# First loop trip peeled on four engines, with the waits that are trivial for block 0 made conditional

A Trainium2 kernel in raw Bass, reviewed for correctness before it was run.

## The reference

~~~python
import numpy as np
import jax
import jax.numpy as jnp
def _softmax(x, axis=-1):
    return jax.nn.softmax(x, axis=axis)
def _gelu(x):
    return jax.nn.gelu(x, approximate=True)
def _silu(x):
    return jax.nn.silu(x)
def _sigmoid(x):
    return jax.nn.sigmoid(x)
def _layernorm(x, axis=-1, eps=1e-05):
    m = jnp.mean(x, axis=axis, keepdims=True)
    v = jnp.var(x, axis=axis, keepdims=True)
    return (x - m) / jnp.sqrt(v + eps)
def _scatter_add(tgt, idx, src, axis=0):
    return tgt.at[idx].add(src)
def _segment_sum(src, seg, n):
    return jax.ops.segment_sum(src, seg, n)
kernel_name = 'mk_adaln_d1_jaxref_r8_6a9619'
def setup_inputs(seed: int=0):
    np.random.seed(seed)
    _w = jnp.asarray
    def _L0_attn_setup():
        import jax, jax.numpy as jnp
        import numpy as np
        EPS = 1.1920929e-07
        def _rms(x):
            return x * jax.lax.rsqrt(jnp.mean(x * x, axis=-1, keepdims=True) + EPS)
        key = jax.random.key(seed)
        k0, k1, k2, k3 = jax.random.split(key, 4)
        B, S, D, DFF = (4, 256, 256, 1024)
        x = jax.random.normal(k0, (B, S, D), dtype=jnp.float32)
        w_qkv = jax.random.normal(k1, (3 * D, D), dtype=jnp.float32) * 0.02
        w_swiglu = jax.random.normal(k2, (2 * DFF, D), dtype=jnp.float32) * 0.02
        w_out = jax.random.normal(k3, (D, DFF), dtype=jnp.float32) * 0.02
        return {'x': x, 'w_qkv': w_qkv, 'w_swiglu': w_swiglu, 'w_out': w_out}
    _L0_attn_in = _L0_attn_setup()
    def _L0_ffn_setup():
        import jax, jax.numpy as jnp
        import numpy as np
        DIM_IN = 256
        DIM_HIDDEN = 1024
        key = jax.random.key(seed)
        k_x, k_g, k_u, k_d = jax.random.split(key, 4)
        s_in = 1.0 / np.sqrt(DIM_IN)
        s_hid = 1.0 / np.sqrt(DIM_HIDDEN)
        x = jax.random.normal(k_x, (4, 256, DIM_IN), dtype=jnp.float32)
        w_gate = jax.random.uniform(k_g, (DIM_HIDDEN, DIM_IN), jnp.float32, -s_in, s_in)
        w_up = jax.random.uniform(k_u, (DIM_HIDDEN, DIM_IN), jnp.float32, -s_in, s_in)
        w_down = jax.random.uniform(k_d, (DIM_IN, DIM_HIDDEN), jnp.float32, -s_hid, s_hid)
        return {'x': x, 'w_gate': w_gate, 'w_up': w_up, 'w_down': w_down}
    _L0_ffn_in = _L0_ffn_setup()
    _L0_c = _w((lambda *s: np.random.randn(*s).astype(np.float32) * 0.05)(16, 256))
    _L0_wmod = _w((lambda *s: np.random.randn(*s).astype(np.float32) * 0.05)(256, 6 * 256) * 256 ** (-0.5))
    _d = {'L0_attn_x': _L0_attn_in['x'], 'L0_attn_w_qkv': _L0_attn_in['w_qkv'], 'L0_attn_w_swiglu': _L0_attn_in['w_swiglu'], 'L0_attn_w_out': _L0_attn_in['w_out'], 'L0_ffn_w_gate': _L0_ffn_in['w_gate'], 'L0_ffn_w_up': _L0_ffn_in['w_up'], 'L0_ffn_w_down': _L0_ffn_in['w_down'], 'L0_c': _L0_c, 'L0_wmod': _L0_wmod}
    _x0 = _d['L0_attn_x']
    _d['L0_attn_x'] = jax.random.normal(jax.random.fold_in(jax.random.key(seed), 1), (16, 256, 256), dtype=_x0.dtype)
    del _x0
    return _d
def reference(L0_attn_x, L0_attn_w_qkv, L0_attn_w_swiglu, L0_attn_w_out, L0_ffn_w_gate, L0_ffn_w_up, L0_ffn_w_down, L0_c, L0_wmod):
    def _L0_attn_ref(x, w_qkv, w_swiglu, w_out):
        import jax, jax.numpy as jnp
        import numpy as np
        EPS = 1.1920929e-07
        def _rms(x):
            return x * jax.lax.rsqrt(jnp.mean(x * x, axis=-1, keepdims=True) + EPS)
        qkv = _rms(x) @ w_qkv.T
        q, k, v = jnp.split(qkv, 3, axis=-1)
        q = _rms(q)
        k = _rms(k)
        w = jnp.exp(k)
        kv_cum = jnp.cumsum(w * v, axis=1)
        w_cum = jnp.cumsum(w, axis=1)
        y = jax.nn.sigmoid(q) * (kv_cum / (w_cum + 1e-06))
        uv = y @ w_swiglu.T
        u, g = jnp.split(uv, 2, axis=-1)
        return x + u * jax.nn.silu(g) @ w_out.T
    def _L0_ffn_ref(x, w_gate, w_up, w_down):
        import jax, jax.numpy as jnp
        import numpy as np
        DIM_IN = 256
        DIM_HIDDEN = 1024
        gate = jnp.einsum('bsd,hd->bsh', x, w_gate)
        up = jnp.einsum('bsd,hd->bsh', x, w_up)
        gated = jax.nn.silu(gate) * up
        return jnp.einsum('bsh,dh->bsd', gated, w_down)
    x = L0_attn_x
    mod = (_silu(L0_c) @ L0_wmod).reshape(L0_c.shape[0], 6, 1, -1)
    sa, ca, ga, sb, cb, gb = (mod[:, 0], mod[:, 1], mod[:, 2], mod[:, 3], mod[:, 4], mod[:, 5])
    ga = (2 * (ga >= 0) - 1) * jnp.maximum(jnp.abs(ga), 0.25)
    gb = (2 * (gb >= 0) - 1) * jnp.maximum(jnp.abs(gb), 0.25)
    h = _layernorm(x, axis=-1) * (1 + ca) + sa
    x = x + ga * _L0_attn_ref(h, L0_attn_w_qkv, L0_attn_w_swiglu, L0_attn_w_out)
    h = _layernorm(x, axis=-1) * (1 + cb) + sb
    x = x + gb * _L0_ffn_ref(h, L0_ffn_w_gate, L0_ffn_w_up, L0_ffn_w_down)
    return x
_drawn_inputs = setup_inputs
def setup_inputs(seed=0):
    import zlib
    import numpy as np
    out = dict(_drawn_inputs(seed))
    spreads = {}
    factors = {'L0_attn_w_qkv': 8.0,
     'L0_attn_w_swiglu': 8.0,
     'L0_attn_w_out': 8.0,
     'L0_ffn_w_gate': 5.331,
     'L0_ffn_w_up': 5.071,
     'L0_ffn_w_down': 5.069}
    for name, (base, spread) in spreads.items():
        noise = np.random.default_rng([zlib.crc32(name.encode()), seed]).standard_normal(out[name].shape)
        drawn = base * np.exp(spread * noise) if base else spread * noise
        out[name] = jnp.asarray(drawn.astype(out[name].dtype))
    for name, factor in factors.items():
        out[name] = (out[name] * factor).astype(out[name].dtype)
    return out
~~~

## The kernel before

This version passed the check below.

Parts that the change does not touch are left out, as marked.

~~~python
from contextlib import ExitStack
import concourse.bass as bass
from concourse import mybir
P = 128
F32 = mybir.dt.float32
F32R = mybir.dt.float32r
ACT = mybir.ActivationFunctionType
ALU = mybir.AluOpType
NBATCH, SEQ, D, HID = 16, 256, 256, 1024
BPB = 2
TOK = BPB * SEQ
NBLK = NBATCH // BPB
TILES = TOK // P
TPB = SEQ // P
KD = D // P
HT = HID // P
PAIRS = 2 * HT
EPS_LN = 1e-5
EPS_RMS = 1.1920929e-07
EPS_DEN = 1e-6
QKV0 = 0
SW0 = QKV0 + KD * 3 * D
# ... lines 23 to 25 left out
WCOLS = DN0 + HT * D
CH = 512
NCH = WCOLS // CH
NST = 3
NAB = 4
NACT = 2
def chunks_to(col):
    return -(-col // CH)
def adaln_kernel(nc, x_dram, xT_dram, w_dram, cT_dram, wmod_dram, out_dram):
    rows_dram = nc.dram_tensor("mod_rows", (2, NBATCH, 2 * D), F32).ap()
    x_blk = x_dram.rearrange("(i b) (t p) d -> i p (b t) d", b=BPB, p=P)
    with ExitStack() as ctx:
        def sb(name, shape, dt=F32):
            return ctx.enter_context(nc.sbuf_tensor(name, shape, dt))
        def sem(name):
            return ctx.enter_context(nc.semaphore(name))
# ... lines 42 to 88 left out
        bank = [ctx.enter_context(nc.psum_tensor(f"bank{k}", [P, 512], F32)) for k in range(8)]
# ... lines 90 to 100 left out
        rows2_loaded = sem("rows2_loaded")
        out_stored = sem("out_stored")
        stats_seen = sem("stats_seen")
        cst_made = sem("cst_made")
# ... lines 105 to 128 left out
        qk_out = sem("qk_out")
        v_out = sem("v_out")
        sq_done = sem("sq_done")
        arg_ready = sem("arg_ready")
# ... lines 133 to 141 left out
        cum_used = sem("cum_used")
        y_ready = sem("y_ready")
        yT_ps = sem("yT_ps")
        yThi_ready = sem("yThi_ready")
        yTlo_ready = sem("yTlo_ready")
        pair_ps = sem("pair_ps")
        th_ready = sem("th_ready")
        tg_done = sem("tg_done")
        a_ready = sem("a_ready")
        ahi_ready = sem("ahi_ready")
        alo_ready = sem("alo_ready")
        acc_done = sem("acc_done")
        x1_ready = sem("x1_ready")
        x1_ps = sem("x1_ps")
        bn2_done = sem("bn2_done")
        mv2_done = sem("mv2_done")
        var2_ready = sem("var2_ready")
        rstd2_ready = sem("rstd2_ready")
        h2_part = sem("h2_part")
        h2_done = sem("h2_done")
        h2T_ps = sem("h2T_ps")
        h2Thi_ready = sem("h2Thi_ready")
        h2Tlo_ready = sem("h2Tlo_ready")
        out_ready = sem("out_ready")
        def by_feat(b):
            return b[:, :].rearrange("p (f t) -> p f t", f=KD)
        def by_tile(b):
            return b[:, :].rearrange("p (t d) -> p t d", t=TPB)
        def cols(e):
            return slice(e * SEQ, (e + 1) * SEQ)
        block = ctx.enter_context(nc.Block())
        @block.sync
        def _(sp):
            def load_chunk(c):
                if c >= NST:
                    sp.wait_ge(whi_ready, c - NST + 1)
                    sp.wait_ge(wlo_ready, c - NST + 1)
                sp.dma_start(stage[:, c % NST, :], w_dram[:, c * CH:(c + 1) * CH]).then_inc(st_loaded[c % NST], 16)
            def load_x(n):
                sp.dma_start(x_sb[:, :, :], x_blk[n]).then_inc(x_loaded, 16)
            def load_xT(n):
                sp.dma_start(base[:, n % 2, :, :], xT_dram[n]).then_inc(xT_loaded, 16)
            def load_rows(which, n, loaded):
                src = rows_dram[which, bass.ds(n * BPB, BPB), :] if not isinstance(n, int) \
                    else rows_dram[which, n * BPB:(n + 1) * BPB, :]
                sp.dma_start(rows[:, :, :], src.partition_broadcast(P)).then_inc(loaded, 16)
            def body(i, more):
                n = i + 1
                if n_is_block(n):
                    sp.wait_ge(h2_done, TILES * i)
                    load_rows(0, n, rows1_loaded)
                if not isinstance(i, int) or i > 0:
                    store(i - 1)
                if n_is_block(n):
                    sp.wait_ge(h_done, TILES * (n + 1))
                load_rows(1, i, rows2_loaded)
                if more:
                    load_x(i + 2)
                    sp.wait_ge(x1_ready, 4 * i + 4)
                    load_xT(i + 2)
            def n_is_block(n):
                return not isinstance(n, int) or n < NBLK
            def store(i):
                sp.wait_ge(out_ready, 4 * i + 4)
                sp.dma_start(out_dram[i], x1T[:, :, :]).then_inc(out_stored, 16)
            sp.dma_start(c_sb[:, :, :], cT_dram).then_inc(c_loaded, 16)
            sp.dma_start(tok[:, :, :].rearrange("p t d -> p (t d)"), wmod_dram).then_inc(wmod_loaded, 16)
            load_x(0)
            for c in range(NST):
                load_chunk(c)
            load_xT(0)
            sp.wait_ge(rows_stored, 16)
            load_rows(0, 0, rows1_loaded)
            for c in range(NST, NCH):
                load_chunk(c)
                if c == 11:
                    sp.wait_ge(h_done, TILES)
                    load_x(1)
                    load_xT(1)
            sp.wait_ge(rows_stored, 32)
            body(0, True)
            with sp.Fori(1, NBLK - 2) as i:
                body(i, True)
            body(NBLK - 2, False)
            body(NBLK - 1, False)
            store(NBLK - 1)
            sp.wait_ge(out_stored, 16 * NBLK)
        @block.gpsimd
        def _(pool):
            def inv_sqrt(out, arg, n, ready):
                pool.tensor_tensor(out, arg, neg_half[:, 0:n], ALU.pow).then_inc(ready, 1)
            def a_lo_part(q, k):
                pool.wait_ge(a_ready, q + 1)
                pool.wait_ge(ahi_ready, q + 1)
                pool.tensor_tensor(a_lo[:, k % NAB, :], act[:, k % NACT, :], a_hi[:, k % NAB, :].bitcast(F32),
                                   ALU.subtract).then_inc(alo_ready, 1)
            def ln1_scale(n):
                pool.wait_ge(var1_ready, n + 1)
                inv_sqrt(rstd1[:, :], var1[:, :], TILES, rstd1_ready)
            def rms_scale(n):
                pool.wait_ge(ms_ready, n + 1)
                inv_sqrt(r1[:, :], ms[:, :], TILES, r1_ready)
            def ln2_scale(i, e):
                pool.wait_ge(var2_ready, BPB * i + e + 1)
                t = slice(TPB * e, TPB * e + TPB)
                inv_sqrt(rstd2[:, t], var2[:, t], TPB, rstd2_ready)
            def qk_scale(n, e):
                pool.wait_ge(arg_ready, 2 * (BPB * n + e) + 2)
                a = qk_arg[:, :, :].rearrange("p t s -> p (t s)")
                r = rqk[:, :, :].rearrange("p t s -> p (t s)")
                w = 2 * TPB
                inv_sqrt(r[:, w * e:w * e + w], a[:, w * e:w * e + w], w, rqk_ready)
            def ww_lo_part(n, e):
                for t in range(TPB):
                    tile = TPB * e + t
                    pool.wait_ge(wv_ready, TILES * n + tile + 1)
                    pool.wait_ge(wwhi_ready, TILES * n + tile + 1)
                    pool.tensor_tensor(ww_lo[:, t, :], tok[:, tile, D:3 * D], ww_hi[:, t, :].bitcast(F32),
                                       ALU.subtract).then_inc(wwlo_ready, 1)
            def body(i, last=False):
                n = i + 1
                for j in range(HT):
                    a_lo_part(PAIRS * i + j, j)
                    if not last:
                        if j == 0:
                            ln1_scale(n)
# ... lines 268 to 270 left out
                ln2_scale(i, 1)
                if not last:
                    qk_scale(n, 0)
                    ww_lo_part(n, 0)
                    qk_scale(n, 1)
                    ww_lo_part(n, 1)
                for j in range(HT, PAIRS):
                    a_lo_part(PAIRS * i + j, j)
            pool.memset(neg_half[:, :], -0.5)
            pool.memset(ident[:, :], 0.0).then_inc(cst_made, 1)
            pool.memset(hy[:, 0, 0:2 * P], 1.0).then_inc(cst_made, 1)
            pool.wait_ge(cst_made, 2)
            pool.affine_select(out=ident[:, :], in_=ident[:, :], compare_op=ALU.not_equal, fill=1.0,
                               base=0, pattern=[[-1, P]], channel_multiplier=1).then_inc(cst_made, 1)
            pool.affine_select(out=hy[:, 0, P:2 * P], in_=hy[:, 0, P:2 * P], compare_op=ALU.is_ge, fill=0.0,
                               base=0, pattern=[[1, P]], channel_multiplier=-1).then_inc(cst_made, 1)
            for r in range(2):
                pool.wait_ge(rows_ready, r + 1)
                pool.dma_start(rows_dram[r], rows_sb[:, r, :]).then_inc(rows_stored, 16)
                if r == 0:
                    pool.wait_ge(rows_stored, 16)
            ln1_scale(0)
            rms_scale(0)
            for e in range(BPB):
                qk_scale(0, e)
                ww_lo_part(0, e)
            with pool.Fori(0, NBLK - 1) as i:
                body(i)
            body(NBLK - 1, True)
        @block.scalar
        def _(se):
            def split_hi(c):
                se.wait_ge(st_loaded[c % NST], 16 * (c // NST + 1))
                se.activation(w_hi[:, c * CH:(c + 1) * CH], stage[:, c % NST, :], ACT.Copy).then_inc(whi_ready, 1)
            def a_hi_part(q, k):
                se.wait_ge(a_ready, q + 1)
                se.activation(a_hi[:, k % NAB, :], act[:, k % NACT, :], ACT.Copy).then_inc(ahi_ready, 1)
            def pair(q, k, prev=True):
                se.wait_ge(pair_ps, q + 1)
                if k:
                    se.wait_ge(alo_ready, q - 1)
                se.activation(act[:, k % NACT, :], gt_ps[k % 2][:, :], ACT.Tanh,
                              scale=0.25 if k % PAIRS < HT else 0.5).then_inc(th_ready, 1)
                if prev:
                    a_hi_part(q - 1, k - 1)
            def square(src, s, accum, ready, wait_for):
                se.wait_ge(*wait_for)
                se.activation(junk[:, s, :], src, ACT.Square, accum_out=accum).then_inc(ready, 1)
            def h_squares(n, e):
                for t in range(TPB * e, TPB * e + TPB):
                    se.wait_ge(h_done, TILES * n + t + 1)
                    if t > 1:
                        se.wait_ge(hsq_ready, TILES * n + t - 1)
                    else:
                        se.wait_ge(sq_done, 2 * TILES * n)
                    se.activation(junk[:, t % 2, :], hy[:, t, :], ACT.Square,
                                  accum_out=hsq[:, t:t + 1]).then_inc(hsq_ready, 1)
            def hT_hi_part(n, e):
                se.wait_ge(hT_ps, BPB * n + e + 1)
                se.activation(hT_hi[:, :, cols(e)], by_feat(mps[e]), ACT.Copy).then_inc(hThi_ready, 1)
            def qk_copy(n, t):
                se.wait_ge(qkv_ps, TILES * n + t + 1)
                if t == 0:
                    se.wait_ge(y_ready, TILES * n)
                    se.wait_ge(mod_ps, 3)
                    se.wait_ge(hsq_ready, TILES * (n + 1))
                se.activation(tok[:, t, 0:2 * D], up_ps[t % 2][:, :], ACT.Copy).then_inc(qk_out, 1)
                se.wait_ge(qk_out, TILES * n + t + 1)
                for s in range(2):
                    if t > 0:
                        se.wait_ge(sq_done, 2 * (TILES * n + t) - 1 + s)
                    se.activation(junk[:, s, :], tok[:, t, s * D:(s + 1) * D], ACT.Square,
                                  accum_out=qk_sq[:, t, s:s + 1]).then_inc(sq_done, 1)
            def exp_tanh(n, t):
                se.wait_ge(rqk_ready, BPB * n + t // TPB + 1)
                se.wait_ge(sq_done, 2 * (TILES * n + t + 1))
                se.activation(tok[:, t, D:2 * D], tok[:, t, D:2 * D], ACT.Exp,
                              scale=rqk[:, t, 1:2]).then_inc(w_ready, 1)
                se.activation(tok[:, t, 0:D], tok[:, t, 0:D], ACT.Tanh,
                              scale=rqk[:, t, 0:1]).then_inc(thq_ready, 1)
            def ww_hi_part(n, e):
                if e:
                    se.wait_ge(cum_ps, TILES * n + TPB)
                for t in range(TPB):
# ... lines 355 to 357 left out
            def den_part(n, t):
                se.wait_ge(cum_ps, TILES * n + t + 1)
                if t > 1:
                    se.wait_ge(y_ready, TILES * n + t - 1)
                se.activation(den[:, t % 2, :], mps[t % 2][:, 0:D], ACT.Copy,
                              bias=EPS_DEN).then_inc(den_ready, 1)
            def yT_hi_part(n, e):
                se.wait_ge(yT_ps, BPB * n + e + 1)
                se.activation(yT_hi[:, :, cols(e)], by_feat(mps[e]), ACT.Copy).then_inc(yThi_ready, 1)
            def h2T_hi_part(i, e):
                se.wait_ge(h2T_ps, BPB * i + e + 1)
                se.activation(hT_hi[:, :, cols(e)], by_feat(acc[e]), ACT.Copy).then_inc(h2Thi_ready, 1)
            def body(i, last=False):
                n = i + 1
                q = PAIRS * i
                for j in range(1, HT):
                    pair(q + j, j)
                    if not last:
                        if j in (2, 3):
                            h_squares(n, j - 2)
                        if j in (5, 6):
                            hT_hi_part(n, j - 5)
                a_hi_part(q + HT - 1, HT - 1)
                if not last:
                    qk_copy(n, 0)
                    qk_copy(n, 1)
# ... lines 384 to 388 left out
                h2T_hi_part(i, 1)
                if not last:
                    ww_hi_part(n, 0)
                    exp_tanh(n, 2)
                    exp_tanh(n, 3)
                for j in range(HT, PAIRS):
                    pair(q + j, j, prev=j > HT)
                    if not last:
                        if j == 8:
                            ww_hi_part(n, 1)
# ... lines 399 to 403 left out
                if last:
                    a_hi_part(q + PAIRS - 1, PAIRS - 1)
                else:
                    pair(q + PAIRS, PAIRS)
            se.wait_ge(c_loaded, 16)
            se.activation(c_th[:, :, :], c_sb[:, :, :], ACT.Tanh, scale=0.5).then_inc(cth_ready, 1)
# ... lines 410 to 422 left out
            qk_copy(0, 2)
            qk_copy(0, 3)
            ww_hi_part(0, 0)
            exp_tanh(0, 2)
            exp_tanh(0, 3)
            split_hi(6)
            split_hi(7)
            ww_hi_part(0, 1)
            den_part(0, 0)
            den_part(0, 1)
            split_hi(8)
            split_hi(9)
            split_hi(10)
            den_part(0, 2)
            den_part(0, 3)
            yT_hi_part(0, 0)
            yT_hi_part(0, 1)
            for c in range(11, NCH):
                split_hi(c)
            pair(0, 0, prev=False)
            with se.Fori(0, NBLK - 1) as i:
                body(i)
            body(NBLK - 1, True)
        @block.vector
        def _(ve):
            def split_lo(c):
                ve.wait_ge(whi_ready, c + 1)
                ve.tensor_tensor(w_lo[:, c * CH:(c + 1) * CH], stage[:, c % NST, :],
                                 w_hi[:, c * CH:(c + 1) * CH].bitcast(F32), ALU.subtract).then_inc(wlo_ready, 1)
            def pair(q, k):
                a = act[:, k % NACT, :]
                ve.wait_ge(th_ready, q + 1)
                ve.scalar_tensor_tensor(out=a, in0=a, scalar=1.0, in1=gt_ps[k % 2][:, :],
                                        op0=ALU.add, op1=ALU.mult).then_inc(tg_done, 1)
                ve.wait_ge(tg_done, q + 1)
                ve.tensor_tensor(a, a, up_ps[k % 2][:, :], ALU.mult).then_inc(a_ready, 1)
            def ln1_stats(n):
                ve.wait_ge(x_loaded, 16 * (n + 1))
                for t in range(TILES):
                    ve.bn_stats(bn1[:, t, :], x_sb[:, t, :]).then_inc(bn1_done, 1)
                ve.wait_ge(bn1_done, TILES * (n + 1))
                ve.sem_inc(stats_seen, 1)
                for t in range(TILES):
                    ve.bn_aggr(mv1[:, t, :], bn1[:, t, :]).then_inc(mv1_done, 1)
                ve.wait_ge(mv1_done, TILES * n + TILES)
                ve.tensor_scalar(var1[:, :], mv1[:, :, 1], EPS_LN, None, ALU.add).then_inc(var1_ready, 1)
            def ln1_h(n, e):
                if e == 0:
                    ve.wait_ge(rows1_loaded, 16 * (n + 1))
                    ve.wait_ge(rstd1_ready, n + 1)
                    ve.wait_ge(yT_ps, BPB * n)
                for t in range(TPB * e, TPB * e + TPB):
                    ve.scalar_tensor_tensor(out=hy[:, t, :], in0=x_sb[:, t, :], scalar=mv1[:, t, 0:1],
                                            in1=rows[:, e, D:2 * D], op0=ALU.subtract,
                                            op1=ALU.mult).then_inc(h_part, 1)
                for t in range(TPB * e, TPB * e + TPB):
                    ve.wait_ge(h_part, TILES * n + t + 1)
                    ve.scalar_tensor_tensor(out=hy[:, t, :], in0=hy[:, t, :], scalar=rstd1[:, t:t + 1],
                                            in1=rows[:, e, 0:D], op0=ALU.mult, op1=ALU.add).then_inc(h_done, 1)
            def rms_prep(n):
                ve.wait_ge(hsq_ready, TILES * (n + 1))
                ve.tensor_scalar(ms[:, :], hsq[:, :], 1.0 / D, EPS_RMS, ALU.mult, ALU.add).then_inc(ms_ready, 1)
                ve.wait_ge(ms_ready, n + 1)
                ve.tensor_scalar(ems[:, :, 0], ms[:, :], 4 * EPS_RMS, None, ALU.mult).then_inc(ems_ready, 1)
                ve.tensor_scalar(ems[:, :, 1], ms[:, :], EPS_RMS, None, ALU.mult).then_inc(ems_ready, 1)
            def hT_parts(n, e):
                ve.wait_ge(hThi_ready, BPB * n + e + 1)
                ve.tensor_tensor(hT_lo[:, :, cols(e)], by_feat(mps[e]), hT_hi[:, :, cols(e)].bitcast(F32),
                                 ALU.subtract).then_inc(hTlo_ready, 1)
                if e == 0:
                    ve.wait_ge(xT_loaded, 16 * (n + 1))
# ... lines 494 to 498 left out
            def gate_of(g, m, n, e):
                if isinstance(n, int):
                    return g[:, m, BPB * n + e:BPB * n + e + 1]
                return g[:, m, bass.ds(BPB * n + e, 1)]
            def v_part(n, t):
                ve.wait_ge(qkv_ps, TILES * n + t + 1)
                if t == 0:
                    ve.wait_ge(r1_ready, n + 1)
                ve.tensor_scalar(tok[:, t, 2 * D:3 * D], gt_ps[t % 2][:, 0:D], r1[:, t:t + 1], None,
                                 ALU.mult).then_inc(v_out, 1)
            def qk_args(n, e):
                t = slice(TPB * e, TPB * e + TPB)
# ... lines 511 to 515 left out
            def wv_part(n, t):
                ve.wait_ge(w_ready, TILES * n + t + 1)
                ve.wait_ge(v_out, TILES * n + t + 1)
                ve.tensor_tensor(tok[:, t, 2 * D:3 * D], tok[:, t, 2 * D:3 * D], tok[:, t, D:2 * D],
                                 ALU.mult).then_inc(wv_ready, 1)
            def y_part(n, t):
                d = den[:, t % 2, :]
                ve.wait_ge(den_ready, TILES * n + t + 1)
                ve.reciprocal(d, d).then_inc(rec_done, 1)
                ve.wait_ge(rec_done, TILES * n + t + 1)
                ve.tensor_tensor(d, d, mps[t % 2][:, D:2 * D], ALU.mult).then_inc(cum_used, 1)
                ve.wait_ge(cum_used, TILES * n + t + 1)
                ve.wait_ge(thq_ready, TILES * n + t + 1)
                ve.scalar_tensor_tensor(out=hy[:, t, :], in0=tok[:, t, 0:D], scalar=1.0, in1=d,
                                        op0=ALU.add, op1=ALU.mult).then_inc(y_ready, 1)
            def yT_lo_part(n, e):
                ve.wait_ge(yThi_ready, BPB * n + e + 1)
                ve.tensor_tensor(yT_lo[:, :, cols(e)], by_feat(mps[e]), yT_hi[:, :, cols(e)].bitcast(F32),
                                 ALU.subtract).then_inc(yTlo_ready, 1)
            def x1_part(i):
                ve.wait_ge(acc_done, 2 * i + 1)
                ve.wait_ge(out_stored, 16 * i)
                for e in range(BPB):
                    for f in range(KD):
                        ve.scalar_tensor_tensor(out=x1T[:, f, cols(e)], in0=acc[f][:, cols(e)],
                                                scalar=gate_of(gates_s, f, i, e),
                                                in1=base[:, i % 2, f, cols(e)],
                                                op0=ALU.mult, op1=ALU.add).then_inc(x1_ready, 1)
            def ln2_stats(i, e):
                ve.wait_ge(x1_ps, BPB * i + e + 1)
                ts = range(TPB * e, TPB * e + TPB)
                for t in ts:
                    ve.bn_stats(bn2[:, t, :], by_tile(mps[e])[:, t % TPB, :]).then_inc(bn2_done, 1)
                ve.wait_ge(bn2_done, TILES * i + TPB * e + TPB)
                ve.sem_inc(stats_seen, 1)
                for t in ts:
                    ve.bn_aggr(mv2[:, t, :], bn2[:, t, :]).then_inc(mv2_done, 1)
                ve.wait_ge(mv2_done, TILES * i + TPB * e + TPB)
                t = slice(TPB * e, TPB * e + TPB)
                ve.tensor_scalar(var2[:, t], mv2[:, t, 1], EPS_LN, None, ALU.add).then_inc(var2_ready, 1)
            def ln2_h(i, e):
                if e == 0:
# ... lines 558 to 563 left out
                for t in range(TPB * e, TPB * e + TPB):
                    ve.wait_ge(h2_part, TILES * i + t + 1)
                    ve.scalar_tensor_tensor(out=hy[:, t, :], in0=hy[:, t, :], scalar=rstd2[:, t:t + 1],
                                            in1=rows[:, e, 0:D], op0=ALU.mult, op1=ALU.add).then_inc(h2_done, 1)
            def h2T_lo_part(i, e):
                ve.wait_ge(h2Thi_ready, BPB * i + e + 1)
                ve.tensor_tensor(hT_lo[:, :, cols(e)], by_feat(acc[e]), hT_hi[:, :, cols(e)].bitcast(F32),
                                 ALU.subtract).then_inc(h2Tlo_ready, 1)
            def out_part(i):
                ve.wait_ge(acc_done, 2 * i + 2)
                for e in range(BPB):
                    for f in range(KD):
                        o = x1T[:, f, cols(e)]
                        ve.scalar_tensor_tensor(out=o, in0=acc[f][:, cols(e)],
                                                scalar=gate_of(gates_s, KD + f, i, e), in1=o,
                                                op0=ALU.mult, op1=ALU.add).then_inc(out_ready, 1)
            def body(i, last=False):
                n = i + 1
                q = PAIRS * i
                for j in range(1, HT):
                    pair(q + j, j)
                    if not last:
                        if j == 1:
                            ln1_stats(n)
# ... lines 588 to 591 left out
                        if j in (5, 6):
                            hT_parts(n, j - 5)
                if not last:
                    v_part(n, 0)
                x1_part(i)
                if not last:
                    v_part(n, 1)
                ln2_stats(i, 0)
                ln2_stats(i, 1)
                if not last:
                    qk_args(n, 0)
                ln2_h(i, 0)
                if not last:
                    v_part(n, 2)
                ln2_h(i, 1)
                if not last:
                    v_part(n, 3)
                    wv_part(n, 0)
                    wv_part(n, 1)
                h2T_lo_part(i, 0)
                h2T_lo_part(i, 1)
                if not last:
                    qk_args(n, 1)
                for j in range(HT, PAIRS):
                    pair(q + j, j)
                    if not last:
                        if j == 8:
                            wv_part(n, 2)
# ... lines 620 to 622 left out
                        if j in (13, 14):
                            yT_lo_part(n, j - 13)
                if not last:
                    pair(q + PAIRS, PAIRS)
                out_part(i)
            ve.wait_ge(cth_ready, 1)
# ... lines 629 to 674 left out
                v_part(0, t)
            wv_part(0, 0)
            wv_part(0, 1)
            qk_args(0, 1)
            wv_part(0, 2)
            wv_part(0, 3)
            split_lo(6)
            split_lo(7)
            y_part(0, 0)
            y_part(0, 1)
            split_lo(8)
            split_lo(9)
            split_lo(10)
            y_part(0, 2)
            y_part(0, 3)
            yT_lo_part(0, 0)
            yT_lo_part(0, 1)
            for c in range(11, NCH):
                split_lo(c)
            pair(0, 0)
            with ve.Fori(0, NBLK - 1) as i:
                body(i)
            body(NBLK - 1, True)
        @block.tensor
        def _(pe):
            def product(out, terms):
                for k, (c, hi, lo) in enumerate(terms):
                    end = k == len(terms) - 1
                    pe.matmul(out, w_hi[:, c:c + P], hi, start=k == 0, stop=False)
                    pe.matmul(out, w_hi[:, c:c + P], lo, start=False, stop=False)
                    last = pe.matmul(out, w_lo[:, c:c + P], hi, start=False, stop=end)
                return last
            def pair(q, w0, j, k, hi, lo):
                for h, ps in ((0, up_ps[k % 2]), (1, gt_ps[k % 2])):
                    last = product(ps[:, :], [(w0 + f * 2 * HID + h * HID + j * P, hi[:, f, :], lo[:, f, :])
                                              for f in range(KD)])
                last.then_inc(pair_ps, 1)
            def S(i, j):
                if j == 0:
                    pe.wait_ge(yThi_ready, BPB * (i + 1))
                    pe.wait_ge(yTlo_ready, BPB * (i + 1))
                pe.wait_ge(a_ready, PAIRS * i + j - 1 if j else PAIRS * i - 1) if not (j == 0 and isinstance(i, int) and i == 0) \
                    else pe.wait_ge(v_out, TILES)
                pair(PAIRS * i + j, SW0, j, j, yT_hi, yT_lo)
            def G(i, j, first_free):
                if j == 0:
                    pe.wait_ge(h2Thi_ready, BPB * (i + 1))
                    pe.wait_ge(h2Tlo_ready, BPB * (i + 1))
                    pe.wait_ge(whi_ready, chunks_to(DN0))
                    pe.wait_ge(wlo_ready, chunks_to(DN0))
                if j < 2 and first_free:
                    pe.wait_ge(qk_out, TILES * (i + 1) + j + 3)
                    pe.wait_ge(v_out, TILES * (i + 1) + j + 3)
                else:
                    pe.wait_ge(a_ready, PAIRS * i + HT + j - 1)
                pair(PAIRS * i + HT + j, GU0, j, j, hT_hi, hT_lo)
            def project(i, j, ph, w0):
                q = PAIRS * i + ph * HT + j
                if j == 0:
                    pe.wait_ge(whi_ready, chunks_to(WO0 + HT * D) if ph == 0 else NCH)
                    pe.wait_ge(wlo_ready, chunks_to(WO0 + HT * D) if ph == 0 else NCH)
                    if ph == 0:
                        pe.wait_ge(out_ready, 4 * i)
                pe.wait_ge(ahi_ready, q + 1)
                pe.wait_ge(alo_ready, q + 1)
                for f in range(KD):
                    c = w0 + j * D + f * P
                    hi, lo = a_hi[:, j % NAB, :], a_lo[:, j % NAB, :]
                    pe.matmul(acc[f][:, :], w_hi[:, c:c + P], hi, start=j == 0, stop=False)
                    pe.matmul(acc[f][:, :], w_hi[:, c:c + P], lo, start=False, stop=False)
                    last = pe.matmul(acc[f][:, :], w_lo[:, c:c + P], hi, start=False, stop=j == HT - 1)
                if j == HT - 1:
                    last.then_inc(acc_done, 1)
            def O(i, j):
                project(i, j, 0, WO0)
            def Dn(i, j):
                project(i, j, 1, DN0)
            def token_to_feature(dst, e, ready):
                for t in range(TPB):
                    for f in range(KD):
                        last = pe.transpose(by_feat(dst)[:, f, t * P:(t + 1) * P],
                                            hy[:, TPB * e + t, f * P:(f + 1) * P], ident[:, :])
# ... lines 757 to 767 left out
            def N(i, e):
                pe.wait_ge(h2_done, TILES * i + TPB * (e + 1))
                token_to_feature(acc[e], e, h2T_ps)
            def Q(n, t):
# ... lines 772 to 795 left out
            def Y(n, e):
                pe.wait_ge(cum_used, TILES * n + 3 + e)
                pe.wait_ge(y_ready, TILES * n + TPB * (e + 1))
                token_to_feature(mps[e], e, yT_ps)
            def body(i, last=False):
                n = i + 1
                S(i, 1)
                for j in range(2, HT):
                    S(i, j)
                    if not last and j in (4, 5):
                        A(n, j - 4)
                    O(i, j - 2)
                O(i, HT - 2)
                if not last:
                    pe.wait_ge(a_ready, PAIRS * i + HT - 1)
                    Q(n, 0)
                O(i, HT - 1)
                if not last:
                    pe.wait_ge(a_ready, PAIRS * i + HT)
                    Q(n, 1)
                    pe.wait_ge(base_done, BPB * (n + 1))
                X(i, 0)
                X(i, 1)
                if not last:
                    for t in (2, 3):
                        pe.wait_ge(qk_out, TILES * n + t - 1)
                        pe.wait_ge(v_out, TILES * n + t - 1)
                        Q(n, t)
                N(i, 0)
                N(i, 1)
                if not last:
                    T(n, 0)
                for j in range(HT):
                    G(i, j, not last)
                    if not last:
                        if j == 1:
                            T(n, 1)
# ... lines 833 to 836 left out
                Dn(i, HT - 2)
                if not last:
                    S(n, 0)
                Dn(i, HT - 1)
# ... lines 841 to 853 left out
            m.then_inc(mod_ps, 1)
            pe.wait_ge(mod_step, 4)
            A(0, 0)
            A(0, 1)
            pe.wait_ge(whi_ready, chunks_to(SW0))
            pe.wait_ge(wlo_ready, chunks_to(SW0))
            for t in range(TILES):
                if t > 1:
                    pe.wait_ge(qk_out, t - 1)
                    pe.wait_ge(v_out, t - 1)
                Q(0, t)
            pe.wait_ge(cst_ready, 2)
            pe.wait_ge(base_done, BPB)
            T(0, 0)
            T(0, 1)
            Y(0, 0)
            Y(0, 1)
            pe.wait_ge(whi_ready, chunks_to(WO0))
            pe.wait_ge(wlo_ready, chunks_to(WO0))
            pe.wait_ge(qk_out, TILES)
            S(0, 0)
            with pe.Fori(0, NBLK - 1) as i:
                body(i)
            body(NBLK - 1, True)
def kernel(L0_attn_x, L0_attn_w_qkv, L0_attn_w_swiglu, L0_attn_w_out, L0_ffn_w_gate, L0_ffn_w_up,
           L0_ffn_w_down, L0_c, L0_wmod):
    import numpy as np
    import concourse.bacc as bacc
    from concourse.bass_utils import run_bass_kernel_spmd
    def rows_by_partition(w):
        k, m = w.shape
        return w.reshape(k // P, P, m).transpose(1, 0, 2).reshape(P, -1)
    x = np.ascontiguousarray(L0_attn_x)
    xT = x.reshape(NBLK, BPB, SEQ, KD, P).transpose(0, 4, 3, 1, 2).reshape(NBLK, P, KD, TOK)
    up_gate = np.concatenate([np.asarray(L0_ffn_w_up), np.asarray(L0_ffn_w_gate)], axis=0)
    weights = np.concatenate([
        rows_by_partition(np.asarray(L0_attn_w_qkv).T),
        rows_by_partition(np.asarray(L0_attn_w_swiglu).T),
        rows_by_partition(np.asarray(L0_attn_w_out).T),
        rows_by_partition(up_gate.T),
        rows_by_partition(np.asarray(L0_ffn_w_down).T),
    ], axis=1)
# ... lines 896 to 903 left out
    args = [nc.dram_tensor(k, a.shape, mybir.dt.from_np(a.dtype), kind="ExternalInput").ap()
            for k, a in arrays.items()]
    out = nc.dram_tensor("outT", (NBLK, P, KD, TOK), F32, kind="ExternalOutput").ap()
    adaln_kernel(nc, *args, out)
    r = run_bass_kernel_spmd(nc, [arrays], core_ids=[0])
    outT = r.results[0]["outT"].reshape(NBLK, P, KD, BPB, SEQ)
    return np.ascontiguousarray(outT.transpose(0, 3, 4, 2, 1).reshape(NBATCH, SEQ, D))
~~~

## The change

The kernel pipelines eight blocks over the engines with hand-placed semaphores. Block 0 has nothing before it, so several of its waits asked a semaphore to reach zero. A helper `later(i)` now emits those waits only when an earlier block exists. For that to be decided at build time, the Pool, Scalar, Vector and Tensor engines each run `body(0)` as straight code before a loop that starts at 1, as the sync engine already did.

~~~diff
--- before.py
+++ after.py
@@ -166,8 +166,10 @@
         def by_feat(b):
             return b[:, :].rearrange("p (f t) -> p f t", f=KD)
         def by_tile(b):
             return b[:, :].rearrange("p (t d) -> p t d", t=TPB)
+        def later(i):
+            return not isinstance(i, int) or i > 0
         def cols(e):
             return slice(e * SEQ, (e + 1) * SEQ)
         block = ctx.enter_context(nc.Block())
         @block.sync
@@ -187,11 +189,12 @@
                 sp.dma_start(rows[:, :, :], src.partition_broadcast(P)).then_inc(loaded, 16)
             def body(i, more):
                 n = i + 1
                 if n_is_block(n):
-                    sp.wait_ge(h2_done, TILES * i)
+                    if later(i):
+                        sp.wait_ge(h2_done, TILES * i)
                     load_rows(0, n, rows1_loaded)
-                if not isinstance(i, int) or i > 0:
+                if later(i):
                     store(i - 1)
                 if n_is_block(n):
                     sp.wait_ge(h_done, TILES * (n + 1))
                 load_rows(1, i, rows2_loaded)
@@ -293,9 +296,10 @@
             rms_scale(0)
             for e in range(BPB):
                 qk_scale(0, e)
                 ww_lo_part(0, e)
-            with pool.Fori(0, NBLK - 1) as i:
+            body(0)
+            with pool.Fori(1, NBLK - 1) as i:
                 body(i)
             body(NBLK - 1, True)
         @block.scalar
         def _(se):
@@ -306,9 +310,9 @@
                 se.wait_ge(a_ready, q + 1)
                 se.activation(a_hi[:, k % NAB, :], act[:, k % NACT, :], ACT.Copy).then_inc(ahi_ready, 1)
             def pair(q, k, prev=True):
                 se.wait_ge(pair_ps, q + 1)
-                if k:
+                if not isinstance(q, int) or q > 1:
                     se.wait_ge(alo_ready, q - 1)
                 se.activation(act[:, k % NACT, :], gt_ps[k % 2][:, :], ACT.Tanh,
                               scale=0.25 if k % PAIRS < HT else 0.5).then_inc(th_ready, 1)
                 if prev:
@@ -320,9 +324,9 @@
                 for t in range(TPB * e, TPB * e + TPB):
                     se.wait_ge(h_done, TILES * n + t + 1)
                     if t > 1:
                         se.wait_ge(hsq_ready, TILES * n + t - 1)
-                    else:
+                    elif later(n):
                         se.wait_ge(sq_done, 2 * TILES * n)
                     se.activation(junk[:, t % 2, :], hy[:, t, :], ACT.Square,
                                   accum_out=hsq[:, t:t + 1]).then_inc(hsq_ready, 1)
             def hT_hi_part(n, e):
@@ -330,9 +334,10 @@
                 se.activation(hT_hi[:, :, cols(e)], by_feat(mps[e]), ACT.Copy).then_inc(hThi_ready, 1)
             def qk_copy(n, t):
                 se.wait_ge(qkv_ps, TILES * n + t + 1)
                 if t == 0:
-                    se.wait_ge(y_ready, TILES * n)
+                    if later(n):
+                        se.wait_ge(y_ready, TILES * n)
                     se.wait_ge(mod_ps, 3)
                     se.wait_ge(hsq_ready, TILES * (n + 1))
                 se.activation(tok[:, t, 0:2 * D], up_ps[t % 2][:, :], ACT.Copy).then_inc(qk_out, 1)
                 se.wait_ge(qk_out, TILES * n + t + 1)
@@ -439,9 +444,10 @@
             yT_hi_part(0, 1)
             for c in range(11, NCH):
                 split_hi(c)
             pair(0, 0, prev=False)
-            with se.Fori(0, NBLK - 1) as i:
+            body(0)
+            with se.Fori(1, NBLK - 1) as i:
                 body(i)
             body(NBLK - 1, True)
         @block.vector
         def _(ve):
@@ -469,9 +475,10 @@
             def ln1_h(n, e):
                 if e == 0:
                     ve.wait_ge(rows1_loaded, 16 * (n + 1))
                     ve.wait_ge(rstd1_ready, n + 1)
-                    ve.wait_ge(yT_ps, BPB * n)
+                    if later(n):
+                        ve.wait_ge(yT_ps, BPB * n)
                 for t in range(TPB * e, TPB * e + TPB):
                     ve.scalar_tensor_tensor(out=hy[:, t, :], in0=x_sb[:, t, :], scalar=mv1[:, t, 0:1],
                                             in1=rows[:, e, D:2 * D], op0=ALU.subtract,
                                             op1=ALU.mult).then_inc(h_part, 1)
@@ -533,9 +540,10 @@
                 ve.tensor_tensor(yT_lo[:, :, cols(e)], by_feat(mps[e]), yT_hi[:, :, cols(e)].bitcast(F32),
                                  ALU.subtract).then_inc(yTlo_ready, 1)
             def x1_part(i):
                 ve.wait_ge(acc_done, 2 * i + 1)
-                ve.wait_ge(out_stored, 16 * i)
+                if later(i):
+                    ve.wait_ge(out_stored, 16 * i)
                 for e in range(BPB):
                     for f in range(KD):
                         ve.scalar_tensor_tensor(out=x1T[:, f, cols(e)], in0=acc[f][:, cols(e)],
                                                 scalar=gate_of(gates_s, f, i, e),
@@ -691,9 +699,10 @@
             yT_lo_part(0, 1)
             for c in range(11, NCH):
                 split_lo(c)
             pair(0, 0)
-            with ve.Fori(0, NBLK - 1) as i:
+            body(0)
+            with ve.Fori(1, NBLK - 1) as i:
                 body(i)
             body(NBLK - 1, True)
         @block.tensor
         def _(pe):
@@ -712,10 +721,10 @@
             def S(i, j):
                 if j == 0:
                     pe.wait_ge(yThi_ready, BPB * (i + 1))
                     pe.wait_ge(yTlo_ready, BPB * (i + 1))
-                pe.wait_ge(a_ready, PAIRS * i + j - 1 if j else PAIRS * i - 1) if not (j == 0 and isinstance(i, int) and i == 0) \
-                    else pe.wait_ge(v_out, TILES)
+                if later(i) or j > 1:
+                    pe.wait_ge(a_ready, PAIRS * i + j - 1)
                 pair(PAIRS * i + j, SW0, j, j, yT_hi, yT_lo)
             def G(i, j, first_free):
                 if j == 0:
                     pe.wait_ge(h2Thi_ready, BPB * (i + 1))
@@ -732,9 +741,9 @@
                 q = PAIRS * i + ph * HT + j
                 if j == 0:
                     pe.wait_ge(whi_ready, chunks_to(WO0 + HT * D) if ph == 0 else NCH)
                     pe.wait_ge(wlo_ready, chunks_to(WO0 + HT * D) if ph == 0 else NCH)
-                    if ph == 0:
+                    if ph == 0 and later(i):
                         pe.wait_ge(out_ready, 4 * i)
                 pe.wait_ge(ahi_ready, q + 1)
                 pe.wait_ge(alo_ready, q + 1)
                 for f in range(KD):
@@ -870,10 +879,12 @@
             Y(0, 1)
             pe.wait_ge(whi_ready, chunks_to(WO0))
             pe.wait_ge(wlo_ready, chunks_to(WO0))
             pe.wait_ge(qk_out, TILES)
+            pe.wait_ge(v_out, TILES)
             S(0, 0)
-            with pe.Fori(0, NBLK - 1) as i:
+            body(0)
+            with pe.Fori(1, NBLK - 1) as i:
                 body(i)
             body(NBLK - 1, True)
 def kernel(L0_attn_x, L0_attn_w_qkv, L0_attn_w_swiglu, L0_attn_w_out, L0_ffn_w_gate, L0_ffn_w_up,
            L0_ffn_w_down, L0_c, L0_wmod):
~~~

## The check

The check is the build for the chip, then a run in the instruction-level simulator with its race detector on. The run must end, and the outputs must be finite and agree with the reference within bounds. The ways it can end:

A. it passes
B. a data race: two accesses to the same memory (SBUF, PSUM or DRAM) that nothing orders, a PSUM bank conflict among them
C. a semaphore race: a wait that different increments can meet, or an increment or clear that is not ordered with a wait and can change what the wait sees
D. deadlock or hang: instructions wait on each other for ever, whether the build finds the cycle, the simulator stops, or the run times out
E. NaN or inf turns up in an output or on the way
F. wrong values: finite, but they differ from the reference by more than the check allows
G. a read of memory that was never written or still holds another tile's data, or an access out of bounds
H. the build refuses the kernel: no space, an operand or instruction that the hardware rules do not allow, or a check of the builder such as low-precision accumulation
I. the chip stops the program with an error

## The review, before the run

The riskiest point is whether every engine still runs each block once. Pool, Scalar, Vector and Tensor run `body(0)`, then `Fori(1, NBLK - 1)` for blocks 1 to 6, then `body(NBLK - 1, True)`: 1 + 6 + 1 = 8. Sync runs 0, then 1 to 5, then 6 and 7, unchanged. Increment totals therefore stay the same, for example 128 on `a_ready` and 32 on `out_ready`.

Next, every wait that can now be missing must have had threshold zero.
- `h2_done`, `TILES * i`: dropped only at i=0. The reload of `rows` there still follows the prologue's `sp.wait_ge(h_done, TILES)`, so `ln1_h(0)` has finished reading.
- `sq_done`, `y_ready` and `yT_ps` with factor n: dropped only at n=0. In `body(0)` n is 1, so `later(n)` holds and the thresholds 8, 4 and 2 are emitted.
- `out_stored`, `16 * i`, and `out_ready`, `4 * i`: dropped only at i=0, before the first use of `x1T` as output and of `acc` by a projection.
- Scalar `pair`: the test moves from `k` to `q > 1`. At q=0 the old code had no wait, and at q=1 it waited for `alo_ready` at 0. At q=2 it waits for 1, as before. The closing `pair(q + PAIRS, PAIRS)` in `body(0)` has q=16 and waits for 15. Loop values are not ints, so they always wait.

`S` deserves the closest look, because its expression was rewritten.
- For j=0 and i>0 the threshold was `PAIRS * i - 1`, and `PAIRS * i + j - 1` gives the same number.
- For i=0, j=1 the threshold was 0 and is dropped. For i=0, j=2 it is still 1.
- For i=0, j=0 the old branch waited for `v_out` at `TILES`. That wait now stands before `S(0, 0)`, beside `qk_out` at `TILES`.

Both pairs of banks that `Q(0, t)` filled, `up_ps` and `gt_ps`, are thus evacuated before `S(0, 0)` and `S(0, 1)` write them. `S(1, 0)`, called from `body(0)`, waits for `a_ready` at 15, so pair 14 has left parity 0.

The prologue-to-`body(0)` seam no longer has a loop entry in it.
- `mps` is rewritten by `A(1, 0)` only after `S(0, 0)` waited for `yThi_ready` and `yTlo_ready` at 2.
- `act[:, 0, :]` is overwritten at q=2 only after `alo_ready` reaches 1. Pool takes that step after `ahi_ready`, so both readers are done.
- `junk` is rewritten by `h_squares(1, 0)` after `sq_done` reaches 8.
- Raw same-engine dependencies keep their semaphores, such as `tg_done`, `h_part` and `rec_done`. A wait for zero ordered nothing, so no happens-before edge is lost.

Int against register indexing: `gate_of` and `load_rows` handle an int explicitly, and `base[:, i % 2, ...]` is valid for either. Block-i helpers were already built with int 7 and block-n helpers with int 0. The int n=1 is new only as a value. The remaining doubt is a helper in the omitted lines that takes "is an int" to mean "is block 0". The visible helpers do not: `gate_of` and `load_rows` only choose an index form, and the old tests also compared with zero.

`later` is defined before the block and is visible to every engine's closure. Shapes, dtypes, the fp32 hi/lo splitting, the PSUM start flags and the allocations are untouched, so numerics and space do not change. Extra instructions cost code size only.

Least trusted place: the rewritten wait in `S`, with its moved `v_out` wait. It holds up in every case.

Chances: A 93%, B 2%, C 1%, D 1%, E 0.5%, F 0.5%, G 0.5%, H 1%, I 0.5%.

Forecast: A.

## The result

The version passed the check.

## Which parts matter

Each of these was run through the same check:

- the change without its part at lines 324 to 334 (from `else:`) of the kernel before: passed the check
- the change without its part at lines 716 to 875 (from `pe.wait_ge(a_ready, PAIRS * i + j - 1 if j else PAIRS * i - 1) if not `) of the kernel before: passed the check

## Why

The change adds no ordering and removes none. Each wait that can now be absent asked a semaphore to reach zero, and such a wait orders nothing.

**Trip count.** With `NBLK` equal to 8, Pool, Scalar, Vector and Tensor each run `body(0)`, then `Fori(1, NBLK - 1)` for blocks 1 to 6, then `body(NBLK - 1, True)`. That is eight blocks, as before. Had one engine kept its loop start at 0 after gaining `body(0)`, it would have run block 0 twice and its counts would have left the other engines behind (not run).

**Which argument `later` receives.** `body(0)` passes i = 0 to some helpers and n = 1 to others. The tests in `qk_copy`, `h_squares` and `ln1_h` look at n, so the thresholds 4, 8 and 2 are still emitted for block 1. Only the prologue, with n = 0, drops them. The tests in `x1_part`, `project` and the sync body look at i, and at i = 0 their thresholds are zero.

**`act` reuse on ScalarE.** The test became `if not isinstance(q, int) or q > 1:`, with threshold `q - 1`. At q = 1 the old threshold was 0. At q = 2 it is 1, which holds the tanh that rewrites `act[:, 0, :]` until Pool's `a_lo_part` for pair 0 has read it. A bound of `q > 2` would have dropped that wait and left Pool's read racing the tanh write (not run).

**PSUM reuse in `S`.** The line `if later(i) or j > 1:` keeps the first real threshold of block 0. `S(0, 2)` waits for `a_ready` at 1, so VectorE has finished reading `up_ps[0]` and `gt_ps[0]` for pair 0. A bound of `j > 2` would have let TensorE write them under those reads (not run). `S(1, 0)` waits for 15, the same number as `PAIRS * i - 1` gave.

**The moved `v_out` wait.** It now stands immediately before `S(0, 0)`, so `gt_ps` is drained first. The order also follows from another path. VectorE issues `wv_part(0, 3)`, which waits for `v_out` at 4, before `yT_lo_part(0, 1)`, and `S(0, 0)` waits for `yTlo_ready` at 2. By this reading the explicit wait could go (not run).

**What the runs show.** The version passed. It also passed with the zero waits on `sq_done` and `y_ready` put back. It passed again without the part at lines 716 to 875, which begins at the old expression in `S`, where `v_out` is waited for inside `S`, and ends at TensorE's loop header; that span also holds the `out_ready` test. Both agree with the reading that the old and new forms are equivalent in those two places.

The runs do not separate the remaining parts. The peel alone, and the conditional waits on `h2_done`, `yT_ps`, `out_stored` and `out_ready`, were not run separately. Neither was the new `S` without the `v_out` line before it.

## On a chip

No run on a chip is shown. From the code, the waits that remain order the same accesses as before, but the four peeled bodies lengthen the instruction streams, and the Trainium skill's "Advanced Engine Details and Errata" describes an instruction cache of two lines of 256 instructions (larger on TensorE). The effect on fetch time is therefore open.

## The review in hindsight

The forecast was right. The deciding step was "every wait that can now be missing must have had threshold zero", carried out semaphore by semaphore and with i and n kept apart. The review noted that in `body(0)` "n is 1, so `later(n)` holds", which is where a helper of this kind is easiest to misapply. The count 1 + 6 + 1 = 8 closed the other main risk.

One point was left short. The review named "the rewritten wait in `S`, with its moved `v_out` wait" as least trusted, and showed that the thresholds in `S` are unchanged and that the moved wait still stands before the writes. It did not note that `yTlo_ready` at 2 already implies `v_out` at 4, through `wv_part(0, 3)` and VectorE's program order. The moved line therefore carried less risk than its ranking suggests.

The doubt about helpers in the omitted lines was stated openly, and the pass removes it as far as the check reaches.

## What to carry to other kernels

When a loop trip is peeled and waits become conditional, work out the threshold of each wait at every index where it is dropped and at the first where it is kept. A dropped threshold must be zero or below, unless the same wait now stands elsewhere before the access or the order also follows from another path, and a kept one must be the old number. Check for each helper whether the test looks at the current block or the next, because one peeled body passes both. Count trips on every engine, since increments and waits must still agree over all blocks.
